# A change to a kernel

A Trainium2 kernel in raw Bass. Each change is traced through the code before it is run; then its result is given, and at the end why.

## The inputs

The reference program's inputs, by name, type and shape:

~~~text
x: float32 [64, 256, 257, 2]
L0_tok_sqrt_eig: float32 [1, 256, 257]
L0_tok_pct: float32 [257, 256, 256]
L0_attn_K: float32 [512, 512]
L0_attn_temperature: float32 [1]
L0_attn_bias: float32 [1]
L0_ffn_W: float32 [7, 160, 160]
L0_ffn_b: float32 [7, 160]
~~~

## The kernel

This version passes the check below. Parts that the changes do not touch are left out, as marked.

~~~python
from contextlib import ExitStack
import numpy as np
import concourse.bass as bass
from concourse import mybir
F32 = mybir.dt.float32
F32R = mybir.dt.float32r
U32 = mybir.dt.uint32
ACT = mybir.ActivationFunctionType
ALU = mybir.AluOpType
AX_X = mybir.AxisListType.X
P = 128
NB, NLAT, MMAX, NLON = 64, 256, 257, 512
TILES = NLAT // P
CH = NLON // P
EPS = 1e-5
GM = 4
GROUPS = (MMAX - 1) // GM
RING1 = 8
SETS = 4
PARTS = GM // 2
ROW = 40
# ... lines 22 to 27 left out
MID = 5
WCOLS = 2 * P
TJ = 8
MAGIC = 12582912.0
def wait(eng, sem, value):
    if isinstance(value, int) and value <= 0:
        return
    eng.wait_ge(sem, value)
class OnChip:
    def __init__(self, nc, ctx):
        def sb(name, shape, dt=F32):
            return ctx.enter_context(nc.sbuf_tensor(name, shape, dt))
# ... lines 40 to 42 left out
        self.band = sb("band", [P, TILES, NLAT])
# ... lines 44 to 58 left out
        self.dc = sb("dc", [NB, NLAT])
# ... lines 60 to 63 left out
def stage1_spectrum(nc, const, xs_in, pct_in, se_in, K_in, others, spec):
    with ExitStack() as ctx:
        def sb(name, shape, dt=F32):
            return ctx.enter_context(nc.sbuf_tensor(name, shape, dt))
        def sem(name):
            return ctx.enter_context(nc.semaphore(name))
        xg = sb("xg", [P, RING1, GM * 2, P])
        pg = sb("pg", [P, RING1, GM * 2, NLAT])
        cg = sb("cg", [P, SETS, GM * 2, P])
        x_top = sb("x_top", [P, 2, P])
# ... lines 74 to 80 stand in the diff
        top_loaded = sem("top_loaded")
        top_scaled = sem("top_scaled")
        top_summed = sem("top_summed")
        loaded = [sem(f"s1_loaded{i}") for i in range(RING1)]
# ... lines 85 to 91 stand in the diff
        top_kept = sem("top_kept")
        block = ctx.enter_context(nc.Block())
        @block.sync
        def _(sp):
            def load(g, b):
                sp.dma_start(xg[:, b], xs_in[:, bass.ds(g * GM * 2, GM * 2), :]).then_inc(loaded[b], 16)
                sp.dma_start(pg[:, b], pct_in[:, bass.ds(g * GM * 2, GM * 2), :]).then_inc(loaded[b], 16)
            sp.dma_start(se[:, :], se_in).then_inc(se_loaded, 16)
            sp.dma_start(x_top[:, :, :], xs_in[:, GROUPS * GM * 2:, :]).then_inc(top_loaded, 16)
            sp.dma_start(p_top[:, :, :], pct_in[:, GROUPS * GM * 2:, :]).then_inc(top_loaded, 16)
            for b in range(RING1):
                load(b, b)
                if b == RING1 // 2:
                    for dst, src in ((Kf[:, :, :], K_in), *others):
                        sp.dma_start(dst, src).then_inc(const_loaded, 16)
            with nc.sync.Fori(RING1, GROUPS - RING1 + 1, RING1) as g0:
                for b in range(RING1):
                    sp.wait_ge(summed, g0 * PARTS + (b - RING1 + 1) * PARTS)
                    load(g0 + b, b)
        @block.vector
        def _(dve):
            def scale(g, b):
                wait(dve, summed, (g - SETS + 1) * PARTS)
                nc.vector.tensor_tensor(
                    cg[:, b % SETS], xg[:, b], se_view(g), ALU.mult).then_inc(scaled, 1)
            def se_view(g):
                v = se[:, bass.ds(g * GM * 2, GM * 2)]
                return v.unsqueeze(2).to_broadcast([P, GM * 2, P])
            dve.wait_ge(se_loaded, 16)
            dve.wait_ge(top_loaded, 32)
            nc.vector.tensor_tensor(
                c_top[:, :, :], x_top[:, :, :],
                se[:, GROUPS * GM * 2:].unsqueeze(2).to_broadcast([P, 2, P]), ALU.mult).then_inc(top_scaled, 1)
            nc.vector.memset(const.rec0[:, :, 1:ROW], 0.0).then_inc(const.rec_filled, 1)
            nc.vector.memset(const.rec0[:, :, 0:1], FAR).then_inc(const.rec_filled, 1)
            for b in range(RING1):
                dve.wait_ge(loaded[b], 32)
                scale(b, b)
                if b == RING1 - 1:
                    dve.wait_ge(const_loaded, 16 * (1 + len(others)))
                    dve.wait_ge(const_hi, 1)
                    nc.vector.tensor_tensor(const.Klo[:, :, :], Kf[:, :, :], const.Khi[:, :, :].bitcast(F32),
                                            ALU.subtract).then_inc(const_lo, 1)
            dve.wait_ge(const_lo, 1)
            with nc.vector.Fori(RING1, GROUPS - RING1 + 1, RING1) as g0:
# ... lines 137 to 140 left out
        def _(pe):
            def multiply(g, b):
                pe.wait_ge(scaled, g + 1)
                wait(pe, copied, (g - SETS + 1) * PARTS)
                for part in range(PARTS):
                    for m in (2 * part, 2 * part + 1):
                        for h in range(2):
                            last = nc.tensor.matmul(bank[(b % SETS) * PARTS + part][:, m % 2, :],
                                                    cg[:, b % SETS, m * 2 + h, :], pg[:, b, m * 2 + h, :],
# ... lines 150 to 156 left out
            for b in range(RING1):
                if b == SETS - 1:
                    pe.wait_ge(top_kept, 1)
                multiply(b, b)
            with nc.tensor.Fori(RING1, GROUPS - RING1 + 1, RING1) as g0:
                for b in range(RING1):
                    multiply(g0 + b, b)
# ... lines 164 to 190 stand in the diff
                    act.wait_ge(const_loaded, 16 * (1 + len(others)))
                    nc.scalar.copy(const.Khi[:, :, :], Kf[:, :, :]).then_inc(const_hi, 1)
# ... lines 193 to 200 stand in the diff
            return ctx.enter_context(nc.sbuf_tensor(name, shape, dt))
        def sem(name):
            return ctx.enter_context(nc.semaphore(name))
        dft, Khi, Klo, band, w16 = const.dft, const.Khi, const.Klo, const.band, const.w16
        tri, ident, temp, bias, rows = const.tri, const.ident, const.temp, const.bias, const.rows
        ones = sb("ones", [P, P])
        mhalf = sb("mhalf", [P, TILES])
        dcT = sb("dcT", [P, TILES, NB])
        xt = sb("xt", [P, 4, 4, NLAT])
# ... lines 210 to 215 left out
        xThi = sb("xThi", [P, 2, CH, NLAT], F32R)
        xTlo = sb("xTlo", [P, 2, CH, NLAT], F32R)
        keyhi = sb("keyhi", [P, CH, NLAT], F32R)
        keylo = sb("keylo", [P, CH, NLAT], F32R)
        th = sb("th", [P, TILES, NLAT])
        lg = sb("lg", [P, TILES, NLAT])
        pr = sb("pr", [P, TILES, NLAT])
        pThi = sb("pThi", [P, TILES, NLAT], F32R)
        pTlo = sb("pTlo", [P, TILES, NLAT], F32R)
# ... lines 225 to 233 left out
        mv2 = sb("mv2", [P, 2, TILES, 2])
        ve = sb("ve", [P, 2, TILES])
        rstd1 = sb("rstd1", [P, 4, TILES])
        rstd2 = sb("rstd2", [P, 2, TILES])
        sc2 = sb("sc2", [P, 2, TILES])
        sh2 = sb("sh2", [P, 2, TILES])
        off = sb("off", [P, TILES])
# ... lines 241 to 254 left out
        ps_l = ctx.enter_context(nc.psum_tensor("ps_l", [P, TILES, NLAT], F32))
        ps_pT = ctx.enter_context(nc.psum_tensor("ps_pT", [P, TILES, NLAT], F32))
# ... lines 257 to 277 left out
        act_out = sem("act_out")
# ... lines 279 to 292 left out
        dve_mv2 = sem("dve_mv2")
# ... lines 294 to 298 left out
        pool_ve = sem("pool_ve")
        pool_rstd1 = sem("pool_rstd1")
        pool_rstd2 = sem("pool_rstd2")
        pool_sc2 = sem("pool_sc2")
# ... lines 303 to 309 left out
        FIRST, LAST = -2, NB + 2
        LOOP = (7, NB - 5)
        def settled(eng):
            eng.nop(nofuse=True)
        def slots(eng, slot):
            for i in range(FIRST, LOOP[0]):
                slot(i, i % 4, lambda n: 0 <= n < NB)
            with eng.Fori(LOOP[0], LOOP[1] - 3, 4) as i0:
                for u in range(4):
                    slot(i0 + u, (LOOP[0] + u) % 4, lambda n: True)
            for i in range(LOOP[1], LAST + 1):
                slot(i, i % 4, lambda n: 0 <= n < NB)
        @block.sync
        def _(sp):
            def load(n, k):
                sp.dma_start(xt[:, k].rearrange("p (h q) w -> p h (q w)", h=2),
                             spec[n].rearrange("(h p q) w -> p h (q w)", h=2, q=2)).then_inc(x_loaded[k], 16)
            for n in range(4):
                load(n, n)
            sp.wait_ge(const.rec_filled, 2)
            empty = recs.rearrange("(p q r) w -> p q r w", p=P, r=8)
            for q in range(NB * NLAT // (P * 8)):
                sp.dma_start(empty[:, q], const.rec0[:, :, :]).then_inc(rec_emptied, 16)
            for dst, src in ffn_consts:
                sp.dma_start(dst, src).then_inc(ffn_loaded, 16)
            def slot(i, k, has):
                if has(i + 6):
                    sp.wait_ge(pe_dft, (i + 2) * 2 + 2)
                    load(i + 6, (k + 2) % 4)
                if has(i - 2):
                    sp.wait_ge(act_out, (i - 2) * 2 + 2)
                    sp.dma_start(out[i - 2].rearrange("(t p) w -> p t w", p=P),
                                 o[:, k % 2]).then_inc(out_stored[k % 2], 16)
            for i in range(FIRST, LOOP[0]):
                slot(i, i % 4, lambda n: 0 <= n < NB)
            with nc.sync.Fori(LOOP[0], LOOP[1] - 7, 4) as i0:
                for u in range(4):
                    slot(i0 + u, (LOOP[0] + u) % 4, lambda n: True)
            for i in range(LOOP[1] - 4, LAST + 1):
                slot(i, i % 4, lambda n: 0 <= n < NB)
            sp.wait_ge(ffn_loaded, 16 * len(ffn_consts))
            sp.wait_ge(out_stored[0], 16 * NB // 2)
            sp.wait_ge(out_stored[1], 16 * NB // 2)
        @block.tensor
        def _(pe):
# ... lines 355 to 361 left out
            def keys(i, k):
                pe.wait_ge(dve_xTlo, i * 2 + 2)
                pe.wait_ge(act_xThi, i * 2 + 2)
                for b in range(2):
                    for e in (2 * b, 2 * b + 1):
                        last = product3(ps_kx[b][:, (e % 2) * NLAT:(e % 2 + 1) * NLAT],
# ... lines 368 to 396 left out
            def rank(n, k):
                pe.wait_ge(pool_mask, n * 4 + 4)
                pe.wait_ge(act_tanh, n + 3 if not isinstance(n, int) else min(n + 3, NB))
# ... lines 400 to 443 left out
        def _(act):
            def slot(i, k, has):
# ... lines 446 to 456 left out
                if has(i):
                    for b in range(2):
                        act.wait_ge(pe_key, i * 2 + b + 1)
                        wait(act, pe_logit, i)
                        nc.scalar.copy(keyhi[:, 2 * b:2 * b + 2, :].rearrange("p e w -> p (e w)"),
                                       ps_kx[b][:, :]).then_inc(act_keyhi, 1)
                if has(i - 3):
# ... lines 464 to 466 left out
                    nc.scalar.copy(pos[:, (k + 1) % 2, :], ps_l[:, 0, 0:3]).then_inc(act_pos, 1)
                if has(i - 1):
                    act.wait_ge(pe_pT, i)
                    wait(act, pe_av, (i - 1) * 2)
                    nc.scalar.copy(pThi[:, :, :], ps_pT[:, :, :]).then_inc(act_pThi, 1)
                if has(i + 1):
# ... lines 473 to 475 left out
                    nc.scalar.copy(xnhi[:, (k + 1) % 4], xn[:, (k + 1) % 2]).then_inc(act_xnhi, 1)
                if has(i + 2):
                    n = i + 2
                    for t in range(TILES):
                        act.wait_ge(pe_dft, n * 2 + t + 1)
                        wait(act, dve_eo, (n - 1) * 4 + 2 * t + 2)
                        nc.scalar.copy(od[:, t, :], ps_dft[t][:, HALF:NLON]).then_inc(act_od, 1)
                if has(i + 1):
                    n = i + 1
                    for t in range(TILES):
                        act.wait_ge(pe_xT, n * 2 + t + 1)
                        wait(act, pe_logit, n - 1)
                        nc.scalar.copy(xThi[:, (k + 1) % 2, :, t * P:(t + 1) * P],
                                       ps_kx[t][:, :].rearrange("p (d w) -> p d w", d=CH)).then_inc(act_xThi, 1)
                if has(i - 2):
                    n = i - 2
                    act.wait_ge(pool_sc2, n * 3 + 3)
                    act.wait_ge(dve_h2, n * 2 + 2)
                    wait(act, pool_rec, (n - 1) * 4)
                    if isinstance(n, int):
# ... lines 496 to 498 left out
                    for t in range(TILES):
                        nc.scalar.activation(o[:, k % 2, t], h2[:, k % 2, t], ACT.Identity,
                                             bias=sh2[:, k % 2, t:t + 1],
                                             scale=sc2[:, k % 2, t:t + 1]).then_inc(act_out, 1)
            slots(nc.scalar, slot)
        @block.vector
        def _(dve):
            def slot(i, k, has):
                if has(i - 1):
                    dve.wait_ge(pool_l, i)
                    wait(dve, pool_nmx, i - 1)
                    for t in range(TILES):
                        nc.vector.tensor_scalar(lg[:, t, :], lg[:, t, :], temp[:, 0:1], None, ALU.mult,
                                                ALU.max, accum_out=mx[:, t:t + 1]).then_inc(dve_max, 1)
                if has(i - 2):
                    n, r4, r2 = i - 2, (k + 2) % 4, k % 2
                    dve.wait_ge(act_exp, n * 2 + 2)
                    nc.vector.reciprocal(rsum[:, :], ssum[:, r2, :]).then_inc(dve_rsum, 1)
                    dve.wait_ge(dve_rsum, n + 1)
                    wait(dve, act_out, (n - 1) * 2)
                    for t in range(TILES):
                        dve.wait_ge(pe_av, n * 2 + t + 1)
                        nc.vector.scalar_tensor_tensor(out=h2[:, r2, t], in0=ps_av[t][:, :],
                                                       scalar=rsum[:, t:t + 1], in1=h[:, r4, t],
                                                       op0=ALU.mult, op1=ALU.add).then_inc(dve_h2, 1)
                if has(i + 1):
                    n, r4, r2 = i + 1, (k + 1) % 4, (k + 1) % 2
# ... lines 526 to 529 left out
                    for t in range(TILES):
                        nc.vector.tensor_scalar(xn[:, r2, t], h[:, r4, t], mv1[:, r4, t, 0:1],
                                                rstd1[:, r4, t:t + 1], ALU.subtract,
                                                ALU.mult).then_inc(dve_xn, 1)
                if has(i):
                    wait(dve, pe_logit, i)
                    for b in range(2):
                        dve.wait_ge(act_keyhi, i * 2 + b + 1)
                        nc.vector.tensor_tensor(
                            keylo[:, 2 * b:2 * b + 2, :].rearrange("p e w -> p (e w)"), ps_kx[b][:, :],
                            keyhi[:, 2 * b:2 * b + 2, :].bitcast(F32).rearrange("p e w -> p (e w)"),
                            ALU.subtract).then_inc(dve_keylo, 1)
                if has(i - 1):
                    dve.wait_ge(act_pThi, i)
                    wait(dve, pe_av, (i - 1) * 2)
                    nc.vector.tensor_tensor(pTlo[:, :, :], ps_pT[:, :, :], pThi[:, :, :].bitcast(F32),
                                            ALU.subtract).then_inc(dve_pTlo, 1)
                if has(i - 2):
                    n, r2 = i - 2, k % 2
                    for t in range(TILES):
                        dve.wait_ge(dve_h2, n * 2 + t + 1)
                        wait(dve, dve_mv2, (n - 1) * 2 + t + 1)
                        nc.vector.bn_stats(bn2[:, t, :], h2[:, r2, t]).then_inc(dve_bn2, 1)
                if has(i + 2):
                    n = i + 2
                    wait(dve, dve_h, (n - 1) * 3 + 3)
                    for t in range(TILES):
                        dve.wait_ge(act_od, n * 2 + t + 1)
                        for s, op in ((0, ALU.add), (1, ALU.subtract)):
                            nc.vector.tensor_tensor(eo[:, t, s, :], ps_dft[t][:, 0:HALF],
                                                    od[:, t, :], op).then_inc(dve_eo, 1)
                if has(i - 2):
                    n, r2 = i - 2, k % 2
                    wait(dve, pool_sc2, (n - 1) * 3)
                    for t in range(TILES):
                        dve.wait_ge(dve_bn2, n * 2 + t + 1)
                        settled(dve)
                        nc.vector.bn_aggr(mv2[:, r2, t, :], bn2[:, t, :]).then_inc(dve_mv2, 1)
                if has(i + 2):
# ... lines 569 to 571 left out
                    nc.vector.tensor_tensor(hv[:, :, :, 1:Q], eo[:, :, :, 1:Q], eo[:, :, :, Q + 1:HALF],
                                            ALU.add).then_inc(dve_h, 1)
                    nc.vector.tensor_tensor(hv[:, :, ::-1, HALF - 1:Q:-1], eo[:, :, :, 1:Q], eo[:, :, :, Q + 1:HALF],
                                            ALU.subtract).then_inc(dve_h, 1)
# ... lines 576 to 578 left out
                if has(i + 1):
                    n, r2 = i + 1, (k + 1) % 2
                    wait(dve, pe_logit, n - 1)
                    for t in range(TILES):
                        dve.wait_ge(act_xThi, n * 2 + t + 1)
                        nc.vector.tensor_tensor(xTlo[:, r2, :, t * P:(t + 1) * P],
                                                ps_kx[t][:, :].rearrange("p (d w) -> p d w", d=CH),
                                                xThi[:, r2, :, t * P:(t + 1) * P].bitcast(F32),
                                                ALU.subtract).then_inc(dve_xTlo, 1)
# ... lines 588 to 593 left out
                if has(i - 2):
                    n, r2 = i - 2, k % 2
                    dve.wait_ge(pool_rstd2, n + 1)
                    wait(dve, pool_rec, (n - 1) * 4)
                    wait(dve, pool_above, n - 1)
                    for t in range(TILES):
                        nc.vector.tensor_scalar(x2[:, r2, t, :], h2[:, r2, t, 0:P], mv2[:, r2, t, 0:1],
                                                rstd2[:, r2, t:t + 1], ALU.subtract,
                                                ALU.mult).then_inc(dve_x2, 1)
                if has(i + 2):
                    n, r4 = i + 2, (k + 2) % 4
                    wait(dve, pool_rstd1, n - 3)
                    for t in range(TILES):
                        dve.wait_ge(dve_bn1, n * 2 + t + 1)
                        settled(dve)
                        nc.vector.bn_aggr(mv1[:, r4, t, :], bn1[:, t, :]).then_inc(dve_mv1, 1)
                if has(i - 2):
# ... lines 611 to 613 left out
                    for t in range(TILES):
                        last = nc.vector.scalar_tensor_tensor(out=wb[:, t, :], in0=x2[:, k % 2, t, 64:128], scalar=0.5,
                                                              in1=w16[:, :], op0=ALU.is_gt, op1=ALU.mult)
                    last.then_inc(dve_wb, 1)
                if has(i + 1):
                    n, r4, r2 = i + 1, (k + 1) % 4, (k + 1) % 2
                    dve.wait_ge(act_xnhi, n + 1)
                    wait(dve, pe_av, (n - 3) * 2)
                    nc.vector.tensor_tensor(xnlo[:, r4], xn[:, r2], xnhi[:, r4].bitcast(F32),
                                            ALU.subtract).then_inc(dve_xnlo, 1)
# ... lines 624 to 628 left out
            nc.vector.memset(mhalf[:, :], -0.5).then_inc(consts_set, 1)
            nc.vector.memset(mask3[:, :, :], 0.0).then_inc(consts_set, 1)
            nc.vector.memset(acc3[:, :, :], 0.0).then_inc(consts_set, 1)
            nc.vector.memset(rec[:, :, :, :], 0.0).then_inc(consts_set, 1)
            dve.wait_ge(pe_dcT, 1)
            nc.vector.tensor_copy(dcT[:, :, :], ps_l[:, :, 0:NB]).then_inc(dcT_set, 1)
# ... lines 635 to 641 stand in the diff
                    nc.gpsimd.tensor_tensor(lg[:, :, :], th[:, :, :], band[:, :, :], ALU.add).then_inc(pool_l, 1)
                if has(i + 1):
                    n, r4 = i + 1, (k + 1) % 4
                    pool.wait_ge(dve_mv1, n * 2 + 2)
                    settled(pool)
                    nc.gpsimd.tensor_scalar(ve[:, 0, :], mv1[:, r4, :, 1], EPS, None, ALU.add).then_inc(pool_ve, 1)
                    pool.wait_ge(pool_ve, (max(n - 3, 0) if isinstance(n, int) else n - 3) + n + 1)
                    wait(pool, dve_xn, (n - 3) * 2)
                    nc.gpsimd.tensor_tensor(rstd1[:, r4, :], ve[:, 0, :], mhalf[:, :], ALU.pow).then_inc(pool_rstd1, 1)
                if has(i - 1):
# ... lines 652 to 657 stand in the diff
                    settled(pool)
                    nc.gpsimd.tensor_scalar(above[:, :, :], x2[:, r2, :, 0:2], 0.5, None, ALU.is_ge).then_inc(pool_above, 1)
                    pool.wait_ge(pool_above, n + 1)
                    nc.gpsimd.tensor_tensor(mask3[:, r2, 0:2], above[:, :, 0], above[:, :, 1], ALU.mult).then_inc(pool_mask, 1)
                    nc.gpsimd.tensor_copy(acc3[:, r2, 0:1], acc3[:, 1 - r2, 2:3]).then_inc(pool_mask, 1)
                    pool.wait_ge(pool_mask, n * 4 + 2)
                    nc.gpsimd.tensor_tensor(acc3[:, r2, 1:2], acc3[:, r2, 0:1], mask3[:, r2, 0:1],
                                            ALU.add).then_inc(pool_mask, 1)
                    pool.wait_ge(pool_mask, n * 4 + 3)
                    nc.gpsimd.tensor_tensor(acc3[:, r2, 2:3], acc3[:, r2, 1:2], mask3[:, r2, 1:2],
                                            ALU.add).then_inc(pool_mask, 1)
                    if not isinstance(n, int) or n + 1 < NB:
                        pool.wait_ge(pool_mask, n * 4 + 4)
                if has(i - 3):
                    n, r4, r2 = i - 3, (k + 1) % 4, (k + 1) % 2
                    if isinstance(n, int):
# ... lines 674 to 678 left out
                    settled(pool)
                    nc.gpsimd.tensor_scalar(nom[:, :], mask3[:, r2, 0:2], -FAR, FAR, ALU.mult,
                                            ALU.add).then_inc(pool_idx, 1)
                    pool.wait_ge(pool_idx, n * 3 + 1)
                    nc.gpsimd.tensor_tensor(fidx[:, :], pos[:, r2, 0:2], nom[:, :], ALU.add).then_inc(pool_idx, 1)
                    pool.wait_ge(pool_idx, n * 3 + 2)
                    settled(pool)
                    nc.gpsimd.tensor_copy(idx[:, r4, :], fidx[:, :]).then_inc(pool_idx, 1)
                    nc.gpsimd.tensor_copy(rec[:, r4, :, 0], rows[:, :]).then_inc(pool_rec, 1)
                    nc.gpsimd.tensor_copy(rec[:, r4, :, 1:5],
                                          v4[:, r2, :].rearrange("p (t g) -> p t g", t=TILES)).then_inc(pool_rec, 1)
                    nc.gpsimd.tensor_copy(rec[:, r4, :, 5], x2[:, r2, :, 29]).then_inc(pool_rec, 1)
                    pool.wait_ge(act_out, n * 2 + 2)
                    settled(pool)
                    nc.gpsimd.tensor_copy(rec[:, r4, :, 8:ROW],
                                          o[:, r2, :, OUT_LO:OUT_LO + OUT_W]).then_inc(pool_rec, 1)
                    pool.wait_ge(pool_rec, n * 4 + 4)
                    pool.wait_ge(pool_idx, n * 3 + 3)
                    settled(pool)
                    nc.gpsimd.tensor_scalar(rows[:, :], rows[:, :], float(NLAT * 16), None, ALU.add)
                    for t in range(TILES):
                        nc.gpsimd.indirect_dma_start(
# ... lines 701 to 721 stand in the diff
            slots(nc.gpsimd, slot)
            for r in range(4):
                pool.wait_ge(rec_sent[r], 32 * (NB // 4))
            nc.gpsimd.tensor_copy(const.count_i[:, :], pos[:, (NB - 1) % 2, 2:3])
def stage3_ffn(nc, const, recs, out):
    with ExitStack() as ctx:
        def sb(name, shape, dt=F32):
            return ctx.enter_context(nc.sbuf_tensor(name, shape, dt))
        def sem(name):
            return ctx.enter_context(nc.semaphore(name))
        Whi, Wlo, W5, W1, W7, fb, ident = const.Whi, const.Wlo, const.W5, const.W1, const.W7, const.fb, const.ident
        rt = sb("rt", [P, 2, TJ, ROW])
# ... lines 734 to 741 left out
        res = sb("res", [P, 4, 2 * TJ])
# ... lines 743 to 747 left out
        ps_y = ctx.enter_context(nc.psum_tensor("ps_y", [P, 512], F32))
# ... lines 749 to 754 left out
        rec_used = sem("rec_used")
# ... lines 756 to 765 left out
        pe_y = sem("pe_y")
        act_y = sem("act_y")
        pe_yT = sem("pe_yT")
        dve_res = sem("dve_res")
        dve_hot = sem("dve_hot")
        scattered = sem("scattered")
        block = ctx.enter_context(nc.Block())
        LAYERS = MID + 1
        TOK = TJ * P
# ... lines 775 to 786 stand in the diff
        @block.sync
        def _(sp):
            def load(s, u):
                sp.dma_start(rt[:, u], recs[bass.ds(s * TOK, TOK), :]
                             .rearrange("(p j) w -> p j w", p=P)).then_inc(rec_loaded[u], 16)
            def load_in_range(s, u):
                load(nc.s_assert_within(s, 0, STEPS - 1), u)
            def body(s, u, coming):
                with coming():
# ... lines 796 to 803 stand in the diff
                r = rt[:, u]
                v = r[:, :, 1:5]
                dve.wait_ge(rec_loaded[u], s * 8 + (16 - 8 * u))
                nc.vector.tensor_scalar(n16[:, :, :], v, 0.0, 16.0, ALU.is_gt, ALU.mult).then_inc(feat_part, 1)
                nc.vector.tensor_copy(oph[:, :], r[:, :, 5]).then_inc(feat_part, 1)
                dve.wait_ge(feat_part, s * 2 + 2)
                f4 = feat[:, :, :].rearrange("p j (q w) -> p j q w", q=2)
                for at in (0, 4):
                    nc.vector.tensor_tensor(f4[:, :, :, at:at + 2], n16[:, :, :].rearrange("p j (b q) -> p j q b", q=2),
                                            v.rearrange("p j (b q) -> p j q b", q=2), ALU.subtract).then_inc(feat_made, 1)
                high = oph[:, :].bitcast(F32).unsqueeze(2).to_broadcast([P, TJ, 2])
                for at in (2, 6):
                    nc.vector.tensor_copy(f4[:, :, :, at], high).then_inc(feat_made, 1)
                nc.vector.tensor_tensor(f4[:, :, :, 3], r[:, :, 5].unsqueeze(2).to_broadcast([P, TJ, 2]), high,
                                        ALU.subtract).then_inc(feat_made, 1)
            def split_tile(s, L, g):
                if g in DVE_HI:
                    dve.wait_ge(act_relu, s * (TILES5 * LAYERS) + (TILES5 * L + g + 1))
                    nc.vector.tensor_copy(act_hi[:, L % 2, g], act_f[:, L % 2, g]).then_inc(dve_hi, 1)
                    dve.wait_ge(dve_hi, s * (len(DVE_HI) * MID) + (len(DVE_HI) * L + DVE_HI.index(g) + 1))
                else:
                    dve.wait_ge(act_hi_made, s * (len(ACT_HI) * MID) + (len(ACT_HI) * L + ACT_HI.index(g) + 1))
                nc.vector.tensor_tensor(act_lo[:, L % 2, g], act_f[:, L % 2, g],
                                        act_hi[:, L % 2, g].bitcast(F32), ALU.subtract).then_inc(dve_lo, 1)
            def split(s, L):
                for g in range(TILES5):
                    split_tile(s, L, g)
            def results(s, u):
                r = rt[:, u]
                dve.wait_ge(pe_yT, s + 1)
                nc.vector.tensor_scalar(res[:, 0].rearrange("p (q a c) -> p q a c", q=2, a=2),
                                        ps_x[0][:, 0:2 * TJ].rearrange("p (c q a) -> p q a c", q=2, a=2),
                                        fb[:, 12:13], -1.0, ALU.add, ALU.max).then_inc(dve_res, 1)
                dve.wait_ge(dve_res, s * 4 + 1)
                nc.vector.tensor_scalar(res[:, 1], res[:, 0], 16.0, MAGIC, ALU.min, ALU.add).then_inc(dve_res, 1)
                dve.wait_ge(dve_res, s * 4 + 2)
                nc.vector.tensor_scalar(res[:, 2], res[:, 1], -MAGIC, 0.0, ALU.add, ALU.max).then_inc(dve_res, 1)
                dve.wait_ge(dve_res, s * 4 + 3)
                nc.vector.tensor_scalar(res[:, 3], res[:, 2], 15.0, None, ALU.min).then_inc(dve_res, 1)
                dve.wait_ge(dve_res, s * 4 + 4)
                nc.vector.tensor_tensor(hot[:, :, :], const.iota[:, :].unsqueeze(1).to_broadcast([P, 2 * TJ, 16]),
                                        res[:, 3].unsqueeze(2).to_broadcast([P, 2 * TJ, 16]), ALU.is_equal).then_inc(dve_hot, 1)
                dve.wait_ge(dve_hot, s + 1)
                dve.wait_ge(oc_free, s + 1)
                for q in range(2):
                    nc.vector.scalar_tensor_tensor(out=oc[:, :, q * 16:(q + 1) * 16], in0=hot[:, q * TJ:(q + 1) * TJ],
                                                   scalar=2.0, in1=r[:, :, 8 + q * 16:24 + q * 16],
# ... lines 851 to 870 stand in the diff
            nc.vector.tensor_tensor(Wlo[:, :, :], const.Wf[:, :, :], Whi[:, :, :].bitcast(F32),
                                    ALU.subtract).then_inc(weight_lo, 1)
            dve.wait_ge(weight_lo, 1)
            nc.vector.tensor_scalar(W1r[:, :, :], W1r[:, :, :], const.sel[:, 1:2], None, ALU.mult).then_inc(weight_lo, 1)
            dve.wait_ge(weight_lo, 3)
            nc.vector.scalar_tensor_tensor(
# ... lines 877 to 884 stand in the diff
                act.wait_ge(feat_T, s + 1)
                for a in range(2):
                    nc.scalar.copy(xin[:, a * 512:(a + 1) * 512], ps_x[a][0:64, :]).then_inc(xin_made, 1)
            def relu(s, L):
                for g in range(TILES5):
                    act.wait_ge(pe_layer, s * (TILES5 * LAYERS) + (TILES5 * L + g + 1))
                    col = (L if g < 4 else 6 + L)
                    nc.scalar.activation(act_f[:, L % 2, g], ps_main[g][:, :], ACT.Relu,
                                         bias=fb[:, col:col + 1]).then_inc(act_relu, 1)
# ... lines 894 to 904 stand in the diff
                for L in range(LAYERS - 2, LAYERS):
# ... lines 906 to 916 stand in the diff
                pe.wait_ge(feat_made, s * 5 + 5)
                pe.nop(nofuse=True)
                for j in range(TJ):
                    last = nc.tensor.transpose(ps_x[j // 4][0:64, (j % 4) * P:(j % 4 + 1) * P], feat[:, j, :], ident[:, :])
                last.then_inc(feat_T, 1)
            def first_layer(s):
                pe.wait_ge(xin_made, s * 2 + 2)
                for g in range(4):
                    wait(pe, act_relu, s * (TILES5 * LAYERS) - 4 + g)
                    nc.tensor.matmul(ps_main[g][:, :], W1[:, g // 2, :], xin[:, (g % 2) * 512:(g % 2 + 1) * 512],
                                     start=True, stop=True).then_inc(pe_layer, 1)
                wait(pe, act_relu, s * (TILES5 * LAYERS))
# ... lines 929 to 932 left out
            def layer(s, L):
                w, src = L - 1, (L - 1) % 2
                def product(out_ap, cols, g, start, stop):
                    nc.tensor.matmul(out_ap, Whi[:, w, cols], act_hi[:, src, g], start=start, stop=False)
                    nc.tensor.matmul(out_ap, Whi[:, w, cols], act_lo[:, src, g], start=False, stop=False)
                    return nc.tensor.matmul(out_ap, Wlo[:, w, cols], act_hi[:, src, g], start=False, stop=stop)
                def split_ready(g):
                    pe.wait_ge(dve_lo, s * (TILES5 * MID) + (TILES5 * w + g + 1))
                def main(g, start):
                    split_ready(g)
                    return product(ps_main[g][:, :], slice(0, P), g, start, not start)
                def main_from_rest(g, stop):
                    at = slice(32 * g, 32 * g + 32)
                    return nc.tensor.matmul(ps_main[g][:, :], W5[at, w, 0:P], act_f[at, src, 4],
                                            start=not stop, stop=stop)
                def rest_from_main(g):
                    nc.tensor.matmul(ps_main[4][32 * g:32 * g + 32, :], W5[:, w, P:P + 32], act_f[:, src, g],
                                     start=True, stop=False)
                main(0, True)
                main(1, True)
                pe.wait_ge(act_relu, s * (TILES5 * LAYERS) + TILES5 * L)
                for g in range(2):
                    main_from_rest(g, True).then_inc(pe_layer, 1)
                for g in range(2, 4):
                    main_from_rest(g, False)
                for g in range(2, 4):
                    main(g, False).then_inc(pe_layer, 1)
                for g in range(4):
                    rest_from_main(g)
                split_ready(4)
                product(ps_main[4][:, :], slice(P, 2 * P), 4, False, True).then_inc(pe_layer, 1)
            def last_layer(s):
                src = (LAYERS - 1) % 2
                pe.wait_ge(act_relu, s * (TILES5 * LAYERS) + TILES5 * LAYERS)
                for g in range(4):
                    nc.tensor.matmul(ps_y[32 * g:32 * g + 32, :], W7[:, 0:32], act_f[:, src, g],
                                     start=True, stop=False)
                nc.tensor.matmul(ps_y[:, :], W7[:, 32:32 + P], act_f[:, src, 4],
                                 start=False, stop=True).then_inc(pe_y, 1)
            def results_T(s):
                pe.wait_ge(act_y, s + 1)
                for c in range(4):
                    last = nc.tensor.matmul(ps_x[0][:, c * 4:c * 4 + 4], y[:, c * P:(c + 1) * P], ident[:, 0:P:32],
# ... lines 976 to 985 stand in the diff
                            features_T(s + 1)
# ... lines 987 to 995 stand in the diff
            def body(s, u, coming):
                pool.wait_ge(rec_used, s + 2)
                pool.nop(nofuse=True)
                for j in range(TJ):
                    nc.gpsimd.indirect_dma_start(
                        out=out_rows, out_offset=bass.IndirectOffsetOnAxis(ap=dest[:, j:j + 1], axis=0),
                        in_=oc[:, j, :], in_offset=None, bounds_check=NB * NLAT * (NLON // OUT_W) - 1,
                        oob_is_err=False).then_inc(scattered, 16)
# ... lines 1004 to 1010 stand in the diff
        spec = nc.dram_tensor("spec", (NB, 2 * NLAT, NLAT), F32, kind="Internal").ap()
        recs = nc.dram_tensor("recs", (NB * NLAT, ROW), F32, kind="Internal").ap()
        const = OnChip(nc, ctx)
        others = [(const.dft[:, :], dft), (const.band[:, :, :], band), (const.w16[:, :], w16), (const.tri[:, :], tri),
                  (const.ident[:, :], ident), (const.temp[:, :], temp.to_broadcast([P, 1])),
# ... lines 1016 to 1018 left out
        stage1_spectrum(nc, const, xs, pct, se, K, others, spec)
        stage2_blocks(nc, const, ffn_consts, spec, recs, out)
        stage3_ffn(nc, const, recs, out)
def constants():
# ... lines 1023 to 1033 left out
    q = np.arange(NLAT)[:, None]
    t = np.arange(NLAT)[None, :]
    inside = (q - 6 <= t) & (t < q + 6)
    band = np.where(inside, 0.0, -10000.0).reshape(TILES, P, NLAT).transpose(1, 0, 2)
# ... lines 1038 to 1041 left out
    for at in (0, 32):
        sel[at:at + 4, 0] = 1.0
        sel[at + 4:at + 7, 1] = 1.0
# ... lines 1045 to 1075 left out
def kernel(**inputs):
# ... lines 1077 to 1080 left out
    xs = x.reshape(NB, 2, P, MMAX, 2).transpose(2, 3, 1, 4, 0).reshape(P, MMAX * 2, P)
    pct = np.asarray(inputs["L0_tok_pct"]).reshape(MMAX, 2, P, NLAT).transpose(2, 0, 1, 3).reshape(P, MMAX * 2, NLAT)
# ... lines 1083 to 1093 left out
    args.append(nc.dram_tensor("out_0_dram", (NB, NLAT, NLON), F32, kind="ExternalOutput").ap())
# ... lines 1095 to 1097 left out
~~~

## The check

Each version is built for the chip and then run in the instruction-level simulator with its race detector on. The run must end, and the outputs must be finite and agree with the reference within bounds. A version can fail by a data race, a semaphore race, a deadlock, NaN or inf, wrong values, a read of memory that it has not written, or a refusal by the build. The simulator fills memory that was never written with NaN and refuses most reads of bytes that still belong to an earlier tile. The race detector takes semaphore waits and drains, with what follows from them, as order. Queue order serves between TensorE's matmuls and transposes, except in the row-tile case below; on another engine it does not order a compute instruction's write after an earlier compute instruction's read, whatever the distance. It also counts as data races, when nothing orders them, two engines on one PSUM bank and 32-partition quadrant, reads included; two matmuls from different row tiles of one tiling mode into one bank and quadrant; and two Pool instructions in which different Q7 cores both read or both write the same 16 partitions, the cores being counted from each operand's start partition. A wait on an engine's compute instruction covers its earlier compute instructions. Most reads of SBUF or PSUM bytes last written under another tensor's name are refused, padding included.

## Change 1, to the kernel above

~~~diff
--- before.py
+++ after.py
@@ -74,7 +74,7 @@
         p_top = sb("p_top", [P, 2, NLAT])
         c_top = sb("c_top", [P, 2, P])
         se = sb("se", [P, MMAX * 2])
-        stage = sb("stage", [P, SETS, GM, NLAT])
+        stage = sb("stage", [P, 2, 2 * GM, NLAT])
         Kf = sb("Kf", [P, CH, NLON])
         bank = [ctx.enter_context(nc.psum_tensor(f"s1b{i}", [P, 2, NLAT], F32)) for i in range(8)]
         se_loaded = sem("se_loaded")
@@ -85,7 +85,7 @@
         scaled = sem("s1_scaled")
         summed = sem("s1_summed")
         copied = sem("s1_copied")
-        stored = [sem(f"s1_stored{i}") for i in range(SETS)]
+        stored = [sem(f"s1_stored{i}") for i in range(2)]
         const_loaded = sem("const_loaded")
         const_hi = sem("const_hi")
         const_lo = sem("const_lo")
@@ -164,27 +164,30 @@
         @block.scalar
         def _(act):
             def copy_out(g, b):
+                half, at = (b // 2) % 2, (b % 2) * GM
                 act.wait_ge(summed, g * PARTS + 1)
-                if isinstance(g, int):
-                    wait(act, stored[b % SETS], 32 * (g // SETS))
-                else:
-                    act.wait_ge(stored[b % SETS], g * (32 // SETS) - (32 // SETS) * (b % SETS))
+                if b % 2 == 0:
+                    if isinstance(g, int):
+                        wait(act, stored[half], 32 * (g // 4))
+                    else:
+                        act.wait_ge(stored[half], g * 8 - 16 * half)
                 for j in range(PARTS):
                     if j > 0:
                         act.wait_ge(summed, g * PARTS + j + 1)
                     if isinstance(g, int) and g == 0 and j == 0:
                         nc.scalar.copy(const.dc[:, :], bank[0][0:NB, 0, :])
-                    nc.scalar.copy(stage[:, b % SETS, 2 * j:2 * j + 2, :],
+                    nc.scalar.copy(stage[:, half, at + 2 * j:at + 2 * j + 2, :],
                                    bank[(b % SETS) * PARTS + j][:, :, :]).then_inc(copied, 1)
                     if isinstance(g, int) and g == 0 and j == 0:
                         act.wait_ge(copied, 1)
                         act.wait_ge(top_summed, 1)
                         nc.scalar.copy(stage[0:NB, 0, 0, :], bank[7][0:NB, 1, :]).then_inc(top_kept, 1)
                         act.wait_ge(top_kept, 1)
-                act.wait_ge(copied, g * PARTS + PARTS)
-                for c in range(2):
-                    act.dma_start(spec[:, bass.ds(g * GM + c * NLAT, GM), :],
-                                  stage[c * NB:(c + 1) * NB, b % SETS]).then_inc(stored[b % SETS], 16)
+                if b % 2 == 1:
+                    act.wait_ge(copied, g * PARTS + PARTS)
+                    for c in range(2):
+                        act.dma_start(spec[:, bass.ds(g * GM + (c * NLAT - GM), 2 * GM), :],
+                                      stage[c * NB:(c + 1) * NB, half]).then_inc(stored[half], 16)
             for b in range(RING1):
                 copy_out(b, b)
                 if b == RING1 // 2:
@@ -193,8 +196,8 @@
             with nc.scalar.Fori(RING1, GROUPS - RING1 + 1, RING1) as g0:
                 for b in range(RING1):
                     copy_out(g0 + b, b)
-            for b in range(SETS):
-                act.wait_ge(stored[b], 32 * (GROUPS // SETS))
+            for half in range(2):
+                act.wait_ge(stored[half], 32 * (GROUPS // 4))
 def stage2_blocks(nc, const, ffn_consts, spec, recs, out):
     with ExitStack() as ctx:
         def sb(name, shape, dt=F32):
@@ -635,7 +638,22 @@
             slots(nc.vector, slot)
         @block.gpsimd
         def _(pool):
+            def output_factors(n, r2):
+                pool.wait_ge(dve_mv2, n * 2 + 2)
+                settled(pool)
+                nc.gpsimd.tensor_scalar(ve[:, 1, :], mv2[:, r2, :, 1], EPS, None, ALU.add).then_inc(pool_ve, 1)
+                pool.wait_ge(pool_ve, n + 1 + (min(n + 4, NB) if isinstance(n, int) else n + 4))
+                nc.gpsimd.tensor_tensor(rstd2[:, r2, :], ve[:, 1, :], mhalf[:, :], ALU.pow).then_inc(pool_rstd2, 1)
+                pool.wait_ge(pool_rstd2, n + 1)
+                wait(pool, act_out, (n - 1) * 2)
+                settled(pool)
+                nc.gpsimd.tensor_scalar(sc2[:, r2, :], rstd2[:, r2, :], 1.0, None, ALU.add).then_inc(pool_sc2, 1)
+                nc.gpsimd.tensor_tensor(off[:, :], mv2[:, r2, :, 0], rstd2[:, r2, :], ALU.mult).then_inc(pool_sc2, 1)
+                pool.wait_ge(pool_sc2, n * 3 + 2)
+                nc.gpsimd.tensor_tensor(sh2[:, r2, :], dcT[:, :, bass.ds(n, 1)].rearrange("p t o -> p (t o)"), off[:, :],
+                                        ALU.subtract).then_inc(pool_sc2, 1)
             def slot(i, k, has):
+                draining = isinstance(i, int) and i >= NB
                 if has(i - 1):
                     pool.wait_ge(act_tanh, i)
                     wait(pool, act_exp, (i - 1) * 2)
@@ -652,6 +670,8 @@
                     pool.wait_ge(dve_max, i * 2)
                     settled(pool)
                     nc.gpsimd.tensor_scalar(nmx[:, :], mx[:, :], -1.0, None, ALU.mult).then_inc(pool_nmx, 1)
+                if has(i - 2) and draining:
+                    output_factors(i - 2, k % 2)
                 if has(i - 3):
                     n, r2 = i - 3, (k + 1) % 2
                     pool.wait_ge(dve_x2, n * 2 + 2)
@@ -701,21 +721,8 @@
                             out=recs[:, :], out_offset=bass.IndirectOffsetOnAxis(ap=idx[:, r4, t:t + 1], axis=0),
                             in_=rec[:, r4, t, :], in_offset=None, bounds_check=NB * NLAT - 1,
                             oob_is_err=False).then_inc(rec_sent[r4], 16)
-                if has(i - 2):
-                    n, r2 = i - 2, k % 2
-                    pool.wait_ge(dve_mv2, n * 2 + 2)
-                    settled(pool)
-                    nc.gpsimd.tensor_scalar(ve[:, 1, :], mv2[:, r2, :, 1], EPS, None, ALU.add).then_inc(pool_ve, 1)
-                    pool.wait_ge(pool_ve, n + 1 + (min(n + 4, NB) if isinstance(n, int) else n + 4))
-                    nc.gpsimd.tensor_tensor(rstd2[:, r2, :], ve[:, 1, :], mhalf[:, :], ALU.pow).then_inc(pool_rstd2, 1)
-                    pool.wait_ge(pool_rstd2, n + 1)
-                    wait(pool, act_out, (n - 1) * 2)
-                    settled(pool)
-                    nc.gpsimd.tensor_scalar(sc2[:, r2, :], rstd2[:, r2, :], 1.0, None, ALU.add).then_inc(pool_sc2, 1)
-                    nc.gpsimd.tensor_tensor(off[:, :], mv2[:, r2, :, 0], rstd2[:, r2, :], ALU.mult).then_inc(pool_sc2, 1)
-                    pool.wait_ge(pool_sc2, n * 3 + 2)
-                    nc.gpsimd.tensor_tensor(sh2[:, r2, :], dcT[:, :, bass.ds(n, 1)].rearrange("p t o -> p (t o)"), off[:, :],
-                                            ALU.subtract).then_inc(pool_sc2, 1)
+                if has(i - 2) and not draining:
+                    output_factors(i - 2, k % 2)
             pool.wait_ge(consts_set, 5)
             pool.wait_ge(dcT_set, 1)
             pool.wait_ge(rec_emptied, 16 * (NB * NLAT // (P * 8)))
@@ -775,12 +782,13 @@
         STEPS = NB * NLAT // TOK
         TILES5 = 5
         DVE_HI, ACT_HI = (0, 2, 4), (1, 3)
-        def steps(eng, ahead, body):
+        def steps(eng, at_once, ahead, body, phases=1):
             count = eng.value_load(const.count_i[0:1, 0:1], min_val=0, max_val=NB * NLAT)
+            at_once()
             with eng.If(count > 0):
                 ahead()
-            with eng.Fori(0, STEPS, 2) as s0:
-                for u in range(2):
+            with eng.Fori(0, STEPS, phases) as s0:
+                for u in range(phases):
                     s = s0 + u
                     with eng.If(count > s * TOK):
                         body(s, u, lambda: eng.If(count > (s + 1) * TOK))
@@ -796,8 +804,8 @@
                     sp.wait_ge(rec_used, s + 1)
                     sp.nop(nofuse=True)
                     load_in_range(s + 1, 1 - u)
-            sp.wait_ge(start, 2)
-            steps(nc.sync, lambda: load(0, 0), body)
+            load(0, 0)
+            steps(nc.sync, lambda: None, lambda: sp.nop(), body, phases=2)
         @block.vector
         def _(dve):
             def features(s, u):
@@ -851,20 +859,20 @@
                                                    op0=ALU.mult, op1=ALU.add)
                 nc.vector.tensor_copy(dest[:, :], r[:, :, 0]).then_inc(rec_used, 1)
             def first():
-                features(0, 0)
-                split(0, 0)
+                for L in range(2):
+                    split(0, L)
             def body(s, u, coming):
-                split(s, 1)
+                split(s, 2)
                 with coming():
                     features(s + 1, 1 - u)
-                for L in range(2, LAYERS - 1):
+                for L in range(3, LAYERS - 1):
                     split(s, L)
                 with coming():
-                    split(s + 1, 0)
+                    for L in range(2):
+                        split(s + 1, L)
                 results(s, u)
             nc.vector.memset(feat[:, :, :], 0.0).then_inc(start, 1)
-            nc.vector.memset(rt[:, :, :, :], 0.0).then_inc(rec_used, 1)
-            nc.vector.memset(res[:, :, :], 0.0).then_inc(start, 1)
+            nc.vector.memset(res[:, :, :], 0.0).then_inc(rec_used, 1)
             dve.wait_ge(weight_hi, 2)
             nc.vector.tensor_tensor(W1r[:, :, :], const.W1f[:, :, :], W1h[:, :, :].bitcast(F32),
                                     ALU.subtract).then_inc(weight_lo, 1)
@@ -877,8 +885,9 @@
                 out=W1[:, :, :].rearrange("p a b -> p (a b)"),
                 in0=W1h[:, :, :].bitcast(F32).rearrange("p a b -> p (a b)"), scalar=const.sel[:, 0:1],
                 in1=W1r[:, :, :].rearrange("p a b -> p (a b)"), op0=ALU.mult, op1=ALU.add).then_inc(weight_lo, 1)
-            dve.wait_ge(start, 2)
-            steps(nc.vector, first, body)
+            dve.wait_ge(start, 1)
+            dve.wait_ge(rec_used, 1)
+            steps(nc.vector, lambda: features(0, 0), first, body, phases=2)
         @block.scalar
         def _(act):
             def round_in(s):
@@ -894,11 +903,14 @@
                     if L < LAYERS - 1 and g in ACT_HI:
                         nc.scalar.activation(act_hi[:, L % 2, g], ps_main[g][:, :], ACT.Relu,
                                              bias=fb[:, col:col + 1]).then_inc(act_hi_made, 1)
+            def copy_y(s):
+                act.wait_ge(pe_y, s + 1)
+                nc.scalar.copy(y[:, :], ps_y[:, :]).then_inc(act_y, 1)
             def first():
-                round_in(0)
-                relu(0, 0)
+                for L in range(2):
+                    relu(0, L)
             def body(s, u, coming):
-                for L in range(1, LAYERS - 2):
+                for L in range(2, LAYERS - 2):
                     relu(s, L)
                 with coming():
                     round_in(s + 1)
@@ -906,11 +918,12 @@
                     relu(s, L)
                 with coming():
                     relu(s + 1, 0)
-                act.wait_ge(pe_y, s + 1)
-                nc.scalar.copy(y[:, :], ps_y[:, :]).then_inc(act_y, 1)
+                copy_y(s)
+                with coming():
+                    relu(s + 1, 1)
             nc.scalar.copy(W1h[:, :, :], const.W1f[:, :, :]).then_inc(weight_hi, 1)
             nc.scalar.copy(Whi[:, :, :], const.Wf[:, :, :]).then_inc(weight_hi, 1)
-            steps(nc.scalar, first, body)
+            steps(nc.scalar, lambda: round_in(0), first, body)
         @block.tensor
         def _(pe):
             def features_T(s):
@@ -976,10 +989,10 @@
                                             start=True, stop=True)
                 last.then_inc(pe_yT, 1)
             def first():
-                features_T(0)
                 first_layer(0)
+                layer(0, 1)
             def body(s, u, coming):
-                for L in range(1, LAYERS):
+                for L in range(2, LAYERS):
                     layer(s, L)
                     if L == LAYERS - 3:
                         with coming():
@@ -987,9 +1000,11 @@
                 with coming():
                     first_layer(s + 1)
                 last_layer(s)
+                with coming():
+                    layer(s + 1, 1)
                 results_T(s)
             pe.wait_ge(weight_lo, 4)
-            steps(nc.tensor, first, body)
+            steps(nc.tensor, lambda: features_T(0), first, body)
         @block.gpsimd
         def _(pool):
             out_rows = out.rearrange("n k (g w) -> (n k g) w", w=OUT_W)
@@ -1004,7 +1019,7 @@
                 pool.wait_ge(scattered, s * (16 * TJ) + 16 * TJ)
                 pool.sem_inc(oc_free, 1)
             nc.gpsimd.memset(oc[:, :, :], 0.0).then_inc(oc_free, 1)
-            steps(nc.gpsimd, lambda: pool.nop(), body)
+            steps(nc.gpsimd, lambda: None, lambda: pool.nop(), body)
 def build(nc, xs, pct, se, K, temp, bias, W1, Wm, W5, W7, fb, dft, band, w16, row, tri, ident, sel, iota, out):
     ctx = ExitStack()
     with ctx:
~~~

### Trace

1. Hunks in order.
 - `stage` becomes `[P, 2, 2*GM, NLAT]`, and `stored` shrinks to two semaphores.
 - `copy_out` fills one half of `stage` with two groups. It waits on `stored[half]` at even `b` and stores to `spec` at odd `b`. The final waits become `32*(GROUPS//4)`.
 - The Pool code for `ve[:,1]`, `rstd2`, `sc2`, `off`, `sh2` becomes `output_factors(n, r2)`. For `i >= NB` it runs before the mask block, otherwise at its old place.
 - Stage 3 `steps` gains `at_once` and `phases`. SP's `load(0, 0)` comes before the count. The `rt` memset and SP's wait on `start` go, and the `res` memset now raises `rec_used`.
 - DVE, ACT and PE run layer 1 of the next step one step ahead.

2. Stage 1 sizes. The old shape has 4·4·256 elements per partition and the new one 2·8·256, so both are 4096. For g=0..7 the halves are 0,0,1,1,0,0,1,1 and `at` alternates 0,4. The DMA takes `stage[c*NB:(c+1)*NB, half]`, [64,8,256]. At g=1 the `spec` start is 4 + (c·256 − 4) = c·256, rows 0..7. At g=63 it is 248 + c·256. The shapes agree and the rows tile without overlap.

3. Stage 1 reuse. Could a copy overwrite a half still being stored? At g=4 the wait is `32 * (g // 4)` = 32, which is both DMAs of groups 0,1. At g=6 it is 32 on half 1. At g=8 `g * 8 - 16 * half` gives 64, two uses of half 0. At g=10 it is 80−16=64. At g=60, b=4 it is 480, fifteen uses. The final 512 equals 16 uses × 32. Odd groups follow the even group's wait on the same queue. Each wait needs every increment issued so far, so no partial DMA completion can satisfy it.

4. Stage 1 store against copies. The odd group's `act.wait_ge(copied, g * PARTS + PARTS)` is 4 at g=1, and a wait on an engine's compute instruction covers its earlier compute instructions, so group 0's copies are included. The extra write `stage[0:NB, 0, 0, :]` is closed by `act.wait_ge(top_kept, 1)`. PE's wait on `copied` still gets two increments per group.

5. Pool counts in `output_factors`. With NB=64, `draining` covers i=64 (n=62) and i=65 (n=63); at i=66 n=64 does not exist. The `pool_ve` target at n=62 is 63+min(66,64)=127: 64 increments from the first-norm block and 63 here. At n=63 it is 128. Both are reachable, so the move leaves the counts right.

6. Pool order at slot 64. Could the earlier `pool.wait_ge(dve_mv2, n * 2 + 2)` be waiting for something that needs Pool's later work? Pool now runs: `pool_l` for 63, `nmx` for 63, then `output_factors(62)` waiting for `dve_mv2` ≥ 126, and only then the block of n=61 whose four increments bring `pool_mask` to 248. Previously the mask and record work of n=61 came first.

7. DVE at slot 64, in program order: `lg` for 63, `h2` for 62, no `has(i+1)`, no `has(i)`, then `if has(i - 1)`: `dve.wait_ge(act_pThi, i)`, which is 64, then `pTlo`. After that come `bn_stats` for 62 and `bn_aggr(mv2[...])` for 62. Slot 63 has left `dve_mv2` at 124 (n=0..61). So 126 needs DVE to pass `act_pThi` ≥ 64.

8. ACT at slot 64. `pThi` is incremented once per block in `if has(i - 1)`, so the 64th increment is the slot-64 copy for n=63. In ACT's program that block stands after `if has(i - 3)`, which ends in `nc.scalar.copy(pos[:, (k + 1) % 2, :], ps_l[:, 0, 0:3]).then_inc(act_pos, 1)`. Here n=61. ACT's queue is strict FIFO by the Trainium skill's tensor-engine text, so `pThi` of 63 cannot pass a waiting `pos` copy.

9. What `pos` of 61 needs. Its own waits fall in left-out lines 464 to 466. The copied columns are `rank`'s result, and `rank(n, k)` prints `pe.wait_ge(pool_mask, n * 4 + 4)`, 248 for n=61. Is the index really 61? The copy is under `has(i - 3)` with parity (k+1)%2, and Pool reads `pos[:, r2, 0:2]` with the same parity for `n = i - 3`. `rank`'s other wait, `act_tanh` at `min(n + 3, NB)` = 64, also places `rank(61)` around slot 64. A passing kernel must order this PSUM read after the PE write that makes it, so the copy depends on `pool_mask` ≥ 248.

10. The loop closes. Pool `output_factors(62)` → `dve_mv2` 126 → DVE `pTlo` of 63 → `act_pThi` 64 → ACT `pos` of 61 → PE `rank(61)` → `pool_mask` 248 → Pool, behind `output_factors(62)`. Could another increment meet one of these? `pool_mask` is raised only in the mask block among printed lines; by slot 63 it holds 61·4=244. `act_pThi` holds 63. No timing helps, since each link is a wait in one engine's program order.

11. Slot 65 for contrast: `has(i - 1)` is false (64), so DVE reaches `mv2` of 63 without `pThi`. Only the first draining slot is caught. In the old order Pool finished the n=61 mask before the `mv2` wait, so the same dependency was a chain.

12. Stage 3 initial loads. `load(0, 0)` writes all of `rt[:, 0]`, `[P, TJ, ROW]`, so features read DMA-written bytes after `rec_loaded` reaches 16. With the `rt` memset gone, nothing else writes that buffer first. `rec_used` still gets one initial increment, from the `res` memset. `at_once` runs on DVE, PE and ACT unconditionally: features, transposes and `round_in(0)` pair up even with a zero count.

13. Stage 3 lookahead. ACT's `relu(s + 1, 1)` overwrites `act_f[1]`, which `last_layer(s)` reads (src=5%2=1). `copy_y`'s wait on `pe_y` precedes it. PE's `layer(s + 1, 1)` needs `split(s + 1, 0)`, which DVE runs before `results(s)`; `split(s + 1, 1)` needs `relu(s + 1, 1)`, behind `copy_y`, fed by `last_layer(s)`, which PE issues earlier. No cycle appears there.

14. Weighing. Stage 1 and the printed parts of stage 3 hold. The move of `output_factors` at i=64 makes a wait cycle through Pool, DVE, ACT and PE on every schedule, reached before stage 3. The one unseen link is the `pos` copy's wait on `rank`, which the data dependency demands. The forecast is a hang in stage 2's drain.

Verdict before the run: it deadlocks (chance of passing: 5 in 100).

### Result

The version deadlocked.

~~~text
DeadlockException: Deadlock detected!
simulate(): machine quiescent with 5 timeline(s) still parked — deadlock:
  Core 0: DVE waits for ACT, ACT waits for PE, PE waits for PL, PL waits for DVE.
  The program has branches, so an instruction said to be still to come may never run.
  Core 0: DVE is stuck at I-5324 (EventSemaphore, just before kernel.py:548): act_pThi (Sem146) is 63 and must be >= 64. ACT I-3962 (TensorCopy, kernel.py:474) would add 1, but comes 3 instructions after I-3958, where ACT is stuck.
  Core 0: ACT is stuck at I-3958 (EventSemaphore, just before kernel.py:470): pe_rank (Sem139) is 61 and must be >= 62. PE I-3181 (Matmult, kernel.py:404) would add 1, but comes 2 instructions after I-3179, where PE is stuck; 2 more instructions would add to it.
  Core 0: PE is stuck at I-3179 (EventSemaphore, just before kernel.py:403): pool_mask (Sem173) is 244 and must be >= 248. PL I-6398 (TensorTensor, kernel.py:681) would add 1, but comes 9 instructions after I-6383, where PL is stuck; 11 more instructions would add to it.
  Core 0: PL is stuck at I-6383 (EventSemaphore, just before kernel.py:644): dve_mv2 (Sem162) is 124 and must be >= 126. DVE I-5335 (BNStatsAggregate, kernel.py:570) would add 1, but comes 7 instructions after I-5324, where DVE is stuck; 3 more instructions would add to it.
  Core 0: SP is stuck at I-1058 (DMACopy, kernel.py:344): act_out (Sem147) is 124 and must be >= 126. ACT I-3967 (Activation, kernel.py:503) would add 1, but comes 6 instructions after I-3958, where ACT is stuck; 3 more instructions would add to it.
~~~

## Trying a fix

Steps 6 to 10 already found this. The message shows their loop: PL holds for `dve_mv2` 126 at 124, DVE for `act_pThi` 64 at 63, ACT for `pe_rank` 62 at 61, PE for `pool_mask` 248 at 244. This repair issues the n=61 mask block before the early `output_factors(62)`, keeping that ahead of the records.

~~~diff
--- before.py
+++ after.py
@@ -671,6 +671,4 @@
                     settled(pool)
                     nc.gpsimd.tensor_scalar(nmx[:, :], mx[:, :], -1.0, None, ALU.mult).then_inc(pool_nmx, 1)
-                if has(i - 2) and draining:
-                    output_factors(i - 2, k % 2)
                 if has(i - 3):
                     n, r2 = i - 3, (k + 1) % 2
@@ -689,4 +687,6 @@
                     if not isinstance(n, int) or n + 1 < NB:
                         pool.wait_ge(pool_mask, n * 4 + 4)
+                if has(i - 2) and draining:
+                    output_factors(i - 2, k % 2)
                 if has(i - 3):
                     n, r4, r2 = i - 3, (k + 1) % 4, (k + 1) % 2
~~~

`pool_mask` now reaches 248 before Pool waits for `dve_mv2` 126, so PE, ACT and DVE can advance. Semaphore totals stay the same. Skipping ahead of the record block drops its `act_out` wait before `off` is rewritten, but the `pool_mask` waits cover the earlier Pool read. Printed DVE and ACT waits on `pool_rec` need only records through n=60 at slot 64. Left-out waits and the stage 3 changes, not reached yet, remain the risk. Chance of passing: 85 in 100.

The patched version passed the check.

The run confirms that the cycle is gone; the patched version was not run on a chip. The patch cures the fault: both draining slots keep the early call ahead of the records, and it gives up only the head start over the mask block. Lower down, just before `pool.wait_ge(act_out, n * 2 + 2)`, would likely do too, though left-out waits stand above it. No run tested the stage 1 or stage 3 hunks alone.

## Why change 1 failed

The deciding rule comes from the code: each engine's queue waits in program order, so a wait moved up holds back every increment issued behind it. Before the change, Pool issued the mask block ahead of the `dve_mv2` wait in the slot, and the same waits formed a chain that ended. The patch restores that order and leaves the records behind the factors. No timing opens the cycle, so a chip would hang too (not run).

The trace in hindsight. The forecast was right, and steps 6 to 10 decided it. Step 9 rested on left-out ACT lines for the `pos` copy's wait and inferred it from the data dependency; the message names it as `pe_rank`. Step 11 held slot 65 harmless as it stood. The patched version keeps an early call there but places it after the mask block, so its pass does not test that step as written. The pass shows no fault in the stage 1 and stage 3 changes that steps 2 to 4, 12 and 13 cleared, though no run tested them alone.

To carry over. When a block with a wait is moved ahead of another block on the same engine, follow that wait through the other engines' program order, in each iteration where the order changes, to see whether it needs an increment from the block it now precedes.
